# A change to a kernel

A Trainium2 kernel in Tile for eight cores. Each change is traced through the code before it is run; then its result is given, and at the end why.

## The inputs

From the reference program:

~~~python
kernel_name = 'mk_hybrid_d1_jaxref_r8_eeeca3'
~~~

The reference program's inputs, by name, type and shape, before any split over the cores:

~~~text
L0_attn_a_x: bfloat16 [4, 1024, 128]
L0_attn_a_wq: bfloat16 [128, 128]
L0_attn_a_aq: bfloat16 [16, 128]
L0_attn_a_bq: bfloat16 [128, 16]
L0_attn_a_wk: bfloat16 [128, 128]
L0_attn_a_ak: bfloat16 [16, 128]
L0_attn_a_bk: bfloat16 [128, 16]
L0_attn_a_wv: bfloat16 [128, 128]
L0_attn_a_av: bfloat16 [16, 128]
L0_attn_a_bv: bfloat16 [128, 16]
L0_attn_a_wo: bfloat16 [128, 128]
L0_attn_a_ao: bfloat16 [16, 128]
L0_attn_a_bo: bfloat16 [128, 16]
L0_attn_b_Wq: bfloat16 [128, 128]
L0_attn_b_bq: bfloat16 [128]
L0_attn_b_Wkd: bfloat16 [128, 64]
L0_attn_b_bkd: bfloat16 [64]
L0_attn_b_Wku: bfloat16 [32, 256]
L0_attn_b_bku: bfloat16 [256]
L0_attn_b_Wo: bfloat16 [128, 128]
L0_attn_b_bo: bfloat16 [128]
L0_ffn_router_w: bfloat16 [8, 128]
L0_ffn_w1: bfloat16 [8, 512, 128]
L0_ffn_w2: bfloat16 [8, 128, 512]
~~~

## The kernel

This version passes the check below.

~~~python
import math
import ml_dtypes
import numpy as np
import concourse.bass as bass
from concourse import mybir
BF = mybir.dt.bfloat16
F32 = mybir.dt.float32
U32 = mybir.dt.uint32
ACT = mybir.ActivationFunctionType
ALU = mybir.AluOpType
ET = mybir.EngineType
D = 128
H = 16
EPS = 1e-5
SCALE = 1.0 / math.sqrt(8.0)
KB = 1024
LOW, HIGH = 1e-20, 1e30
def input_shard_spec():
    return {"L0_attn_a_x": (("core_a", "core_b"), None, None)}
class Lane:
    def __init__(self):
        self.q = []
        self.due = 0.0
class Side:
    def __init__(self):
        self.lanes = [Lane(), Lane()]
        self.now = 0.0
    def add(self, gen, lane=0):
        ln = self.lanes[lane]
        if not ln.q:
            ln.due = self.now
        ln.q.append(gen)
    def step(self, lane=0):
        ln = self.lanes[lane]
        while ln.q:
            try:
                ln.due = max(ln.due, self.now) + next(ln.q[0])
                return True
            except StopIteration:
                ln.q.pop(0)
        return False
    def advance(self, dt):
        self.now += dt
        for i, ln in enumerate(self.lanes):
            while ln.q and ln.due <= self.now:
                self.step(i)
    def until(self, cond):
        while not cond():
            a = self.step(0)
            b = self.step(1)
            assert a or b
    def drain(self):
        while self.step(0) or self.step(1):
            pass
def kernel(tc, ins, outs):
    nc = tc.nc
    out = outs[0]
    groups = [list(range(8))]
    bf = ml_dtypes.bfloat16
    eye = np.eye(128, dtype=bf)
    hm = np.zeros((128, 16), np.float32)
    for p in range(128):
        hm[p, p // 8] = 1.0
    kk = np.arange(128)[:, None]
    qq = np.arange(64)[None, :]
    dm = np.stack([(kk <= 2 * qq + p) for p in range(2)]).astype(bf)
    qp_np = np.stack([256.0 * np.arange(4)[None, :] + 2 * np.arange(128)[:, None] + a for a in range(2)])
    qp_d = nc.inline_tensor(qp_np.astype(np.float32), name="qp_c")
    ki_d = nc.inline_tensor(np.broadcast_to(np.arange(1024, dtype=np.float32), (128, 1024)).copy(), name="ki_c")
    eye_d = nc.inline_tensor(eye, name="eye_c")
    hm_d = nc.inline_tensor(hm, name="hm_c")
    dm_d = nc.inline_tensor(dm, name="dm_c")
    with (
        tc.sbuf_pool(name="cst", bufs=1) as cst,
        tc.sbuf_pool(name="wk", bufs=2) as wk,
        tc.sbuf_pool(name="pp", bufs=1) as pp,
        tc.psum_pool(name="ps", bufs=1) as ps,
    ):
        cnt = {"big": 0, "hp": 0, "y": 0}
        def big():
            i = cnt["big"] % 3
            cnt["big"] += 1
            return ps.tile([128, 1024], F32, name=f"big{i}", offset=i * 4 * KB)
        def hpt():
            i = cnt["hp"] % 2
            cnt["hp"] += 1
            return ps.tile([128, 1024], F32, name=f"hp{i}", offset=i * 4 * KB)
        def yt():
            i = cnt["y"] % 3
            cnt["y"] += 1
            return ps.tile([128, 2, 128], F32, name=f"y{i}", offset=(4 + i) * 2 * KB)
        def acct():
            return ps.tile([128, 2, H, 9], F32, name="acc", offset=12 * KB)
        def misc(shape, dt):
            return ps.tile(shape, dt, name="misc", offset=14 * KB)
        def pro(i, shape, dt):
            return ps.tile(shape, dt, name=f"pro{i}", offset=i * 2 * KB)
        SP, AC, PL = nc.sync, nc.scalar, nc.gpsimd
        xin = ins["L0_attn_a_x"]
        xk = cst.tile([128, 8, D], BF, name="xk")
        xv = xin[0].rearrange("(k p) d -> p k d", p=128)
        ident = cst.tile([128, 128], BF, name="ident")
        a4 = [cst.tile([64, 128], BF, name=f"a4_{i}") for i in range(2)]
        b4 = [cst.tile([128, 2, 32], BF, name=f"b4_{i}") for i in range(2)]
        w4 = cst.tile([128, 4, 128], BF, name="w4")
        hmt = cst.tile([128, 16], F32, name="hmt")
        dmt = cst.tile([128, 64], BF, name="dmt")
        xo = cst.tile([128, 4, D], BF, name="xo")
        warm = cst.tile([128, 512], BF, name="warm")
        names = ["q", "k", "v", "o"]
        for b in b4:
            nc.vector.memset(b[:], 0.0)
        nc.vector.memset(warm[:], 0.0)
        def ld(eng, dst, src):
            eng.dma_start(out=dst, in_=src)
        def ldw(eng, i):
            ld(eng, w4[:, i, :], ins[f"L0_attn_a_w{names[i]}"][:, :])
        def lda(eng, i):
            ld(eng, a4[i // 2][32 * (i % 2) : 32 * (i % 2) + 16, :], ins[f"L0_attn_a_a{names[i]}"][:, :])
        def ldb(eng, i):
            ld(eng, b4[i // 2][:, i % 2, 0:16], ins[f"L0_attn_a_b{names[i]}"][:, :])
        par_pe = nc.tensor.partition_id() % 2
        nc.scalar.preload_act_table_set("natural_log_exp_and_others")
        ld(SP, xk[:, 4:8, :], xv[:, 4:8, :])
        ld(AC, ident[:], eye_d[:, :])
        ldb(PL, 0)
        ldb(PL, 1)
        ldw(SP, 0)
        lda(AC, 0)
        ldw(SP, 1)
        lda(AC, 1)
        ld(SP, hmt[:], hm_d[:, :])
        ld(AC, xk[:, 0:4, :], xv[:, 0:4, :])
        ldb(PL, 2)
        ldb(PL, 3)
        ldw(SP, 2)
        lda(AC, 2)
        par = nc.sync.partition_id() % 2
        ld(SP, dmt[:], dm_d[bass.ds(par, 1), :, :].rearrange("a p f -> p (a f)"))
        ldw(SP, 3)
        lda(SP, 3)
        xov = xin[0].rearrange("(t p a) d -> a p t d", p=128, a=2)
        ld(SP, xo[:], xov[bass.ds(par, 1)].rearrange("a p t d -> (a p) t d"))
        qpos = cst.tile([128, 4], F32, name="qpos")
        ld(SP, qpos[:], qp_d[bass.ds(par, 1), :, :].rearrange("a p t -> p (a t)"))
        rw = cst.tile([8, 128], BF, name="rw")
        ld(SP, rw[:], ins["L0_ffn_router_w"][:, :])
        w1t = cst.tile([128, 1, 4096], BF, name="w1t")
        w2t = cst.tile([128, 4, 1024], BF, name="w2t")
        nc.sync.dma_start_transpose(out=w1t[:], in_=ins["L0_ffn_w1"][:, :, :].rearrange("e f d -> (e f) d"))
        nc.sync.dma_start_transpose(out=w2t[:], in_=ins["L0_ffn_w2"][:, :, :].rearrange("e d f -> (e d) f"))
        wqb = cst.tile([128, 128], BF, name="wqb")
        ld(SP, wqb[:], ins["L0_attn_b_Wq"][:, :])
        wkd = cst.tile([128, 64], BF, name="wkd")
        ld(SP, wkd[:], ins["L0_attn_b_Wkd"][:, :])
        wku = cst.tile([65, 256], BF, name="wku")
        ld(SP, wku[0:32, :], ins["L0_attn_b_Wku"][:, :])
        ld(SP, wku[32:64, :], ins["L0_attn_b_Wku"][:, :])
        ld(SP, wku[64:65, :], ins["L0_attn_b_bku"][None, :])
        wob = cst.tile([128, 128], BF, name="wob")
        ld(SP, wob[:], ins["L0_attn_b_Wo"][:, :])
        bqb = cst.tile([128, 1], BF, name="bqb")
        ld(SP, bqb[:], ins["L0_attn_b_bq"][:, None])
        bkb = cst.tile([128, 1], BF, name="bkb")
        ld(SP, bkb[:], ins["L0_attn_b_bku"][0:128][:, None])
        bkd = cst.tile([64, 1], BF, name="bkd")
        ld(SP, bkd[:], ins["L0_attn_b_bkd"][:, None])
        bob = cst.tile([1, 128], BF, name="bob")
        ld(SP, bob[:], ins["L0_attn_b_bo"][None, :])
        ones1 = cst.tile([1, 128], BF, name="ones1")
        mhalf = cst.tile([128, 8], F32, name="mhalf")
        econ = cst.tile([128, 2], F32, name="econ")
        iot = cst.tile([128, 8], F32, name="iot")
        bkdf = cst.tile([64, 1], F32, name="bkdf")
        ones128 = cst.tile([128, 128], BF, name="ones128")
        cxs = cst.tile([128, 4, H, 8], BF, name="cxs")
        okc = [cst.tile([128, 2], BF, name=f"okc{i}") for i in range(2)]
        bad = [cst.tile([128, 1], U32, name=f"bad{i}") for i in range(2)]
        xTs = [cst.tile([128, 256], BF, name=f"xT{i}") for i in range(2)]
        combs = [cst.tile([128, 2, 8], F32, name=f"comb{i}") for i in range(2)]
        bkbf = cst.tile([128, 1], F32, name="bkbf")
        epst = cst.tile([128, 1], F32, name="epst")
        p0 = [pp.tile([128, 4, 256], BF, name=f"p0_{i}") for i in range(4)]
        p1 = [pp.tile([128, 4, 256], BF, name=f"p1_{i}") for i in range(3)]
        p2 = [pp.tile([128, 8, 128], BF, name=f"p2_{i}") for i in range(2)]
        p3 = [pp.tile([128, 16, 128], BF, name=f"p3_{i}") for i in range(1)]
        va = [cst.tile([128, 8, H, 9], BF, name=f"va{i}") for i in range(2)]
        qm = cst.tile([128, H, 512], BF, name="qm")
        kt = [cst.tile([128, 8, 128], BF, name=f"kt{i}") for i in range(2)]
        xr = [cst.tile([128, 2, D], F32, name=f"xr{i}") for i in range(2)]
        gla = [cst.tile([64, 8, 256], BF, name=f"gla{i}") for i in range(2)]
        gl = [cst.tile([65, 4, 64, 2], BF, name=f"gl{i}") for i in range(2)]
        x3 = [cst.tile([128, 2, D], F32, name=f"x3_{i}") for i in range(2)]
        bT = [cst.tile([64, 128], BF, name=f"bT{i}") for i in range(2)]
        weff = cst.tile([128, 4, 128], BF, name="weff")
        rT = cst.tile([128, 8], BF, name="rT")
        xnT = cst.tile([128, 1024], BF, name="xnT")
        qt = cst.tile([128, 512], BF, name="qt")
        sched = tc.manual_schedule(engines={ET.PE, ET.Activation, ET.DVE, ET.Pool})
        sched.__enter__()
        nc.vector.memset(epst[:], EPS)
        nc.gpsimd.memset(va[0][:, :, :, 8:9], 1.0)
        for t in p1:
            nc.gpsimd.memset(t[:, :, 0:64], 0.0)
        for t in p3:
            nc.gpsimd.memset(t[:, :, 0:64], 0.0)
        def init_late():
            nc.gpsimd.memset(mhalf[:], -0.5)
            nc.gpsimd.memset(econ[:], math.e)
            for e in range(8):
                nc.gpsimd.memset(iot[:, e : e + 1], float(e))
            nc.gpsimd.memset(va[1][:, :, :, 8:9], 1.0)
            for g in gl:
                nc.gpsimd.memset(g[64:65], 1.0)
            nc.gpsimd.memset(ones1[:], 1.0)
            nc.gpsimd.tensor_copy(bkdf[:], bkd[:])
            nc.gpsimd.tensor_copy(bkbf[:], bkb[:])
            nc.gpsimd.memset(ones128[:], 1.0)
        lnt = []
        for g in range(2):
            lnt.append((
                cst.tile([128, 4, 6], F32, name=f"sta{g}"), cst.tile([128, 4, 2], F32, name=f"mva{g}"),
                cst.tile([128, 4], F32, name=f"rsa{g}"), cst.tile([128, 4, D], BF, name=f"xna{g}"),
            ))
        def ln_stats(g):
            st, mv, rs, xn = lnt[g]
            for t in range(4):
                nc.vector.bn_stats(st[:, t, :], xk[:, 4 * g + t, :])
                if t:
                    nc.vector.bn_aggr(mv[:, t - 1, :], st[:, t - 1, :])
                yield
            nc.vector.bn_aggr(mv[:, 3, :], st[:, 3, :])
        def ln_rstd(g):
            st, mv, rs, xn = lnt[g]
            nc.scalar.activation(rs[:], mv[:, :, 1], ACT.Ln, bias=epst[:])
            nc.scalar.activation(rs[:], rs[:], ACT.Exp, scale=-0.5)
        def ln_norm(g, t):
            st, mv, rs, xn = lnt[g]
            nc.vector.tensor_scalar(
                xn[:, t, :], xk[:, 4 * g + t, :], mv[:, t, 0:1], rs[:, t : t + 1], op0=ALU.subtract, op1=ALU.mult
            )
        def weights_a(i, pt):
            k = 32 * (i % 2)
            nc.tensor.matmul(pt, lhsT=w4[:, i, :], rhs=ident[:], start=True, stop=False)
            nc.tensor.matmul(
                pt, lhsT=a4[i // 2][k : k + 16, :], rhs=bT[i // 2][k : k + 16, :], start=False, stop=True
            )
        def q_proj(g, pt):
            nc.tensor.matmul(
                pt, lhsT=weff[:, 0, :],
                rhs=xnT[:, 512 * g : 512 * g + 512].rearrange("p (j a) -> p a j", a=2)[
                    :, bass.ds(par_pe, 1), :
                ].rearrange("p a j -> p (a j)"),
                start=True, stop=True,
            )
        def mask_q(src, h0, h1, half):
            for h in range(h0, h1):
                nc.vector.tensor_scalar(
                    qm[:, h, 256 * half : 256 * half + 256], src, hmt[:, h : h + 1], None, op0=ALU.mult
                )
        def mask_pool(src, h0, h1, half):
            nc.gpsimd.tensor_tensor(
                qm[:, h0:h1, 256 * half : 256 * half + 256],
                src.unsqueeze(1).to_broadcast([128, h1 - h0, 256]),
                hmt[:, h0:h1].unsqueeze(2).to_broadcast([128, h1 - h0, 256]), op=ALU.mult,
            )
        def v_proj(g, pt):
            for k in range(4):
                nc.tensor.matmul(
                    pt[:, k, :], lhsT=xnT[:, 128 * (4 * g + k) : 128 * (4 * g + k) + 128], rhs=weff[:, 2, :],
                    start=True, stop=True,
                )
        def b_t(i, pt):
            nc.tensor.matmul(pt, lhsT=b4[i][:].rearrange("p a b -> p (a b)"), rhs=ident[:], start=True, stop=True)
        wm = pro(6, [128, 512], F32)
        def warmup(n):
            for i in range(n):
                nc.tensor.matmul(wm[:, 0:128], lhsT=warm[:, 0:128], rhs=warm[:, 0:128], start=True, stop=True)
        warmup(28)
        list(ln_stats(1))
        ln_rstd(1)
        bps = pro(0, [64, 128], F32)
        b_t(0, bps[:])
        nc.scalar.mul(bT[0][:], bps[:], 1.0 / 16.0)
        wps = [pro(i, [128, 128], F32) for i in (1, 2, 3)]
        for i in range(2):
            weights_a(i, wps[i][:])
        nc.scalar.copy(weff[:, 0, :], wps[0][:])
        nc.scalar.copy(weff[:, 1, :], wps[1][:])
        tp = pro(4, [128, 4, 128], BF)
        for t in range(4):
            ln_norm(1, t)
            nc.tensor.transpose(tp[:, t, :], lnt[1][3][:, t, :], ident[:])
        ls0 = ln_stats(0)
        next(ls0)
        next(ls0)
        nc.vector.tensor_copy(xnT[:, 512:1024], tp[:].rearrange("p n f -> p (n f)"))
        bps = pro(0, [64, 128], F32)
        b_t(1, bps[:])
        nc.scalar.mul(bT[1][:], bps[:], 1.0 / 16.0)
        warmup(4)
        qp = pro(5, [128, 256], F32)
        q_proj(1, qp[:])
        kp = misc([128, 512], F32)
        nc.tensor.matmul(kp[:], lhsT=weff[:, 1, :], rhs=xnT[:, 512:1024], start=True, stop=True)
        weights_a(2, wps[2][:])
        next(ls0)
        nc.vector.tensor_copy(qt[:, 256:512], qp[:])
        nc.scalar.copy(kt[0][:, 4:8, :].rearrange("p k s -> p (k s)"), kp[:])
        nc.scalar.copy(weff[:, 2, :], wps[2][:])
        list(ls0)
        ln_rstd(0)
        warmup(6)
        mask_pool(qt[:, 256:512], 12, 16, 1)
        done = set()
        def start_v():
            vp = misc([128, 4, 128], F32)
            v_proj(1, vp)
            nc.scalar.copy(va[0][:, 4:8, :, 0:8], vp[:].rearrange("p k (h d) -> p k h d", h=H))
        def startup2():
            yield 0.6
            tp = misc([128, 4, 128], BF)
            for t in range(0, 4, 2):
                ln_norm(0, t)
                ln_norm(0, t + 1)
                yield 0.8
            for t in range(4):
                nc.tensor.transpose(tp[:, t, :], lnt[0][3][:, t, :], ident[:])
            yield 0.5
            nc.vector.tensor_copy(xnT[:, 0:512], tp[:].rearrange("p n f -> p (n f)"))
            yield 0.7
            kp = misc([128, 512], F32)
            nc.tensor.matmul(kp[:], lhsT=weff[:, 1, :], rhs=xnT[:, 0:512], start=True, stop=True)
            yield 0.5
            nc.vector.tensor_copy(kt[0][:, 0:4, :].rearrange("p k s -> p (k s)"), kp[:])
            yield 0.5
            vp = misc([128, 4, 128], F32)
            v_proj(0, vp)
            yield 0.5
            nc.vector.tensor_copy(va[0][:, 0:4, :, 0:8], vp[:].rearrange("p k (h d) -> p k h d", h=H))
            done.add("kv0")
            yield 0.6
            qp = misc([128, 256], F32)
            q_proj(0, qp[:])
            yield 0.6
            nc.vector.tensor_copy(qt[:, 0:256], qp[:])
            for h in range(4, 16, 4):
                mask_pool(qt[:, 0:256], h, h + 4, 0)
            init_late()
            for h in range(0, 4, 2):
                yield 0.6
                mask_q(qt[:, 0:256], h, h + 2, 0)
            done.add("q0")
            yield 0.6
            wps = misc([128, 128], F32)
            weights_a(3, wps[:])
            yield 0.6
            nc.vector.tensor_copy(weff[:, 3, :], wps[:])
            yield 0.6
            rps = misc([128, 8], F32)
            nc.tensor.matmul(rps[:], lhsT=rw[:], rhs=ident[0:8, 0:8], start=True, stop=True)
            yield 0.6
            nc.vector.tensor_copy(rT[:], rps[:])
            yield 0.6
        pc = [0, 0, 0, 0]
        def diag_units(half):
            u = []
            for r in range(4):
                nh = (4, 4, 8, 16)[r]
                for g in range(16 // nh):
                    u.append((half, 4 * half + r, r, range(nh * g, nh * g + nh)))
            return u
        def full_units():
            return [(1, kb, None, range(4 * g, 4 * g + 4)) for g in range(4) for kb in range(4)]
        def exact(ktt, vat):
            kio = wk.tile([128, 1024], F32, name="kio", bufs=1)
            nc.sync.dma_start(out=kio[:], in_=ki_d[:, :])
            with tc.For_i(0, 4, 1) as t:
                with tc.For_i(0, 16, 1) as h:
                    sc = wk.tile([128, 1024], F32, name="xsc", bufs=1)
                    nc.vector.tensor_scalar(
                        sc[:], kio[:], qpos[:, bass.ds(t, 1)], -1e30, op0=ALU.is_gt, op1=ALU.mult
                    )
                    ql = qm[:, bass.ds(h, 1), bass.ds(t * 128, 128)].rearrange("p a n -> p (a n)")
                    for c in range(2):
                        sp = misc([128, 512], F32)
                        nc.tensor.matmul(
                            sp[:], lhsT=ql, rhs=ktt[:, 4 * c : 4 * c + 4, :].rearrange("p k s -> p (k s)"),
                            start=True, stop=True,
                        )
                        nc.vector.tensor_tensor(
                            sc[:, 512 * c : 512 * c + 512], sp[:], sc[:, 512 * c : 512 * c + 512], op=ALU.add
                        )
                    m = wk.tile([128, 2], F32, name="xm", bufs=1)
                    nc.vector.tensor_reduce(m[:, 0:1], sc[:], axis=mybir.AxisListType.X, op=ALU.max)
                    nc.vector.tensor_scalar(m[:, 0:1], m[:, 0:1], -SCALE, None, op0=ALU.mult)
                    pr = wk.tile([128, 1024], BF, name="xp", bufs=1)
                    nc.scalar.activation(
                        pr[:], sc[:], ACT.Exp, scale=SCALE, bias=m[:, 0:1], accum_out=m[:, 1:2]
                    )
                    tp = misc([128, 8, 128], BF)
                    for k in range(8):
                        nc.tensor.transpose(tp[:, k, :], pr[:, 128 * k : 128 * k + 128], ident[:])
                    prT = wk.tile([128, 8, 128], BF, name="xpT", bufs=1)
                    nc.vector.tensor_copy(prT[:], tp[:])
                    op = misc([128, 8], F32)
                    for k in range(8):
                        nc.tensor.matmul(
                            op[:], lhsT=prT[:, k, :],
                            rhs=vat[:, k, bass.ds(h, 1), 0:8].rearrange("p a d -> p (a d)"),
                            start=(k == 0), stop=(k == 7),
                        )
                    nc.vector.reciprocal(m[:, 1:2], m[:, 1:2])
                    nc.vector.tensor_scalar(
                        cxs[:, bass.ds(t, 1), bass.ds(h, 1), :].rearrange("p a b d -> p (a b d)"), op[:],
                        m[:, 1:2], None, op0=ALU.mult,
                    )
        def fill(pt, n):
            for i in range(n):
                nc.tensor.matmul(pt[:, 0:128], lhsT=warm[:, 0:128], rhs=warm[:, 0:128], start=True, stop=True)
        def attention(ktt, vat, side, after, before):
            units = diag_units(1) + full_units() + diag_units(0)
            n_u = len(units)
            sps, pts, accs = {}, {}, {}
            def views(u, sp):
                half, kb, r, heads = u
                nh = len(heads)
                if r == 1:
                    v = sp[:].rearrange("p (b f) -> p b f", b=2)[:, :, 0:384].rearrange("p b (j n) -> p b j n", j=2)
                    return v, (lambda j: v[:, j // 2, j % 2, :])
                v = sp[:].rearrange("p (j n) -> p j n", j=nh)
                return v, (lambda j: v[:, j, :])
            def scores(i):
                half, kb, r, heads = units[i]
                n = 256 if r is None else 256 - 64 * r
                before(i, units[i])
                sp = sps[i] = big()
                _, sv = views(units[i], sp)
                hi = 256 * half + 256
                for j, h in enumerate(heads):
                    nc.tensor.matmul(sv(j), lhsT=ktt[:, kb, :], rhs=qm[:, h, hi - n : hi], start=True, stop=True)
            def softexp(i):
                half, kb, r, heads = units[i]
                nh = len(heads)
                sp = sps.pop(i)
                v, _ = views(units[i], sp)
                ty = r or 0
                pool = (p0, p1, p2, p3)[ty]
                pt = pts[i] = pool[pc[ty] % len(pool)]
                pc[ty] += 1
                if ty == 1:
                    o = pt[:, :, 64:256].rearrange("p (b j) n -> p b j n", b=2)
                    dg = pt[:, :, 64:128]
                elif ty == 3:
                    o = pt[:, :, 64:128]
                    dg = o
                else:
                    o = pt[:]
                    dg = pt[:, :, 0:64]
                nc.scalar.activation(o, v, ACT.Exp, scale=SCALE)
                if r is not None:
                    nc.vector.tensor_tensor(
                        dg, dg, dmt[:].unsqueeze(1).to_broadcast([128, nh, 64]), op=ALU.mult
                    )
            def av(i):
                half, kb, r, heads = units[i]
                pt = pts.pop(i)
                last = i + 1 == n_u or units[i + 1][0] != half
                first = half not in accs
                if first:
                    accs[half] = acct()
                acc = accs[half]
                for j, h in enumerate(heads):
                    if (r or 0) < 2:
                        blocks = [(0, pt[:, j, 0:128]), (1, pt[:, j, 128:256])]
                    else:
                        blocks = [(1, pt[:, j, :])]
                    for t, ap in blocks:
                        nc.tensor.matmul(
                            acc[:, t, h, :], lhsT=ap, rhs=vat[:, kb, h, :],
                            start=first, stop=last, skip_group_check=True,
                        )
                        first = False
                if last:
                    after(half, acc)
            scores(0)
            scores(1)
            for i in range(n_u):
                dt = 0.24 if units[i][2] == 1 else 0.3
                softexp(i)
                side.advance(dt)
                if i + 2 < n_u:
                    scores(i + 2)
                side.advance(dt)
                if i >= 1:
                    av(i - 1)
                if i == n_u - 2:
                    fill(big(), 14)
                side.advance(dt)
            av(n_u - 1)
        def post_attn(n, half, acc, wo_ap, res, bias):
            rc = wk.tile([128, 2, H, 1], F32, name="rc")
            nc.vector.reciprocal(rc[:], acc[:, :, :, 8:9])
            cx = wk.tile([128, 2, H, 8], BF, name="cx")
            nc.vector.tensor_tensor(
                cx[:], acc[:, :, :, 0:8], rc[:].to_broadcast([128, 2, H, 8]), op=ALU.mult
            )
            ok = wk.tile([128, 2, H, 1], F32, name="ok")
            nc.vector.tensor_scalar(ok[:], acc[:, :, :, 8:9], HIGH, None, op0=ALU.is_le)
            nc.vector.scalar_tensor_tensor(
                ok[:], acc[:, :, :, 8:9], LOW, ok[:], op0=ALU.is_ge, op1=ALU.mult
            )
            side.add(range_check(n, half, ok), 1)
            return project(half, cx[:], wo_ap, res, bias)
        def range_check(n, half, ok):
            yield 0.9
            with nc.allow_low_precision("zeros and ones"):
                nc.vector.tensor_reduce(
                    okc[n][:, half : half + 1], ok[:].rearrange("p t h o -> p (t h o)"), axis=mybir.AxisListType.X,
                    op=ALU.min,
                )
            yield 0.7
            if half == 0:
                fp = yt()
                nc.tensor.matmul(fp[:, 0, 0:2], lhsT=ones128[:], rhs=okc[n][:], start=True, stop=True)
                yield 0.4
                nc.vector.tensor_scalar(
                    bad[n][:], fp[:, 0, 0:1], fp[:, 0, 1:2], 255.5, op0=ALU.add, op1=ALU.is_lt
                )
                yield 0.2
        def project(half, cx, wo_ap, res, bias):
            yield 0.9
            tp = misc([128, 2, 128], BF)
            for t in range(2):
                nc.tensor.transpose(tp[:, t, :], cx[:, t].rearrange("p h d -> p (h d)"), ident[:])
            yield 0.4
            cT = wk.tile([128, 2, 128], BF, name="cT")
            nc.vector.tensor_copy(cT[:], tp[:])
            yield 0.4
            yp = misc([128, 2, 128], F32)
            for t in range(2):
                if bias is not None:
                    nc.tensor.matmul(yp[:, t, :], lhsT=ones1[:], rhs=bias, start=True, stop=False)
                nc.tensor.matmul(yp[:, t, :], lhsT=cT[:, t, :], rhs=wo_ap, start=bias is None, stop=True)
            yield 0.4
            nc.vector.tensor_tensor(xr[half][:], yp[:], res, op=ALU.add)
            yield 0.5
        def ln_T(xt, dst, tag):
            st = wk.tile([128, 2, 6], F32, name=f"st{tag}")
            mv = wk.tile([128, 2, 2], F32, name=f"mv{tag}")
            rs = wk.tile([128, 2], F32, name=f"rs{tag}")
            xn = wk.tile([128, 2, D], BF, name=f"xn{tag}")
            for t in range(2):
                nc.vector.bn_stats(st[:, t, :], xt[:, t, :])
            for t in range(2):
                nc.vector.bn_aggr(mv[:, t, :], st[:, t, :])
            nc.vector.tensor_scalar(rs[:], mv[:, :, 1], EPS, None, op0=ALU.add)
            nc.gpsimd.tensor_tensor(rs[:], rs[:], mhalf[:, 0:2], op=ALU.pow)
            yield 2.0
            for t in range(2):
                nc.vector.tensor_scalar(
                    xn[:, t, :], xt[:, t, :], mv[:, t, 0:1], rs[:, t : t + 1], op0=ALU.subtract, op1=ALU.mult
                )
            yield 0.75
            tp = misc([128, 2, 128], BF)
            for t in range(2):
                nc.tensor.transpose(tp[:, t, :], xn[:, t, :], ident[:])
            yield 0.4
            nc.vector.tensor_copy(dst, tp[:].rearrange("p n f -> p (n f)"))
            yield 0.4
        def pre_moe(half, box):
            xT, comb = xTs[half], combs[half]
            yield from ln_T(xr[half], xT[:], "m")
            box.append((xT,))
            lp = misc([128, 2, 8], F32)
            for t in range(2):
                nc.tensor.matmul(lp[:, t, :], lhsT=xT[:, 128 * t : 128 * t + 128], rhs=rT[:], start=True, stop=True)
            yield 0.35
            mx = wk.tile([128, 2, 8], F32, name="mx")
            ix = wk.tile([128, 2, 8], U32, name="ix")
            dd = wk.tile([128, 2], F32, name="dd")
            ed = wk.tile([128, 2], F32, name="ed")
            for t in range(2):
                nc.vector.max(mx[:, t, :], lp[:, t, :])
            nc.vector.tensor_tensor(dd[:], mx[:, :, 1], mx[:, :, 0], op=ALU.subtract)
            nc.gpsimd.tensor_tensor(ed[:], econ[:], dd[:], op=ALU.pow)
            for t in range(2):
                nc.vector.max_index(ix[:, t, :], mx[:, t, :], lp[:, t, :])
            side.add(gates(mx, ix, ed, comb, box), 1)
            yield 0.1
        def gates(mx, ix, ed, comb, box):
            yield 0.7
            ixf = wk.tile([128, 2, 8], F32, name="ixf")
            nc.vector.tensor_copy(ixf[:], ix[:])
            o1 = wk.tile([128, 2, 8], F32, name="o1")
            oh = wk.tile([128, 2, 8], F32, name="oh")
            ib = iot[:].unsqueeze(1).to_broadcast([128, 2, 8])
            nc.vector.tensor_tensor(o1[:], ib, ixf[:, :, 0:1].to_broadcast([128, 2, 8]), op=ALU.is_equal)
            nc.vector.tensor_tensor(oh[:], ib, ixf[:, :, 1:2].to_broadcast([128, 2, 8]), op=ALU.is_equal)
            yield 0.5
            g = wk.tile([128, 2, 2], F32, name="g")
            nc.vector.tensor_tensor(oh[:], oh[:], ed[:].unsqueeze(2).to_broadcast([128, 2, 8]), op=ALU.mult)
            nc.vector.tensor_scalar(g[:, :, 1], ed[:], 1.0, None, op0=ALU.add)
            nc.vector.tensor_tensor(o1[:], o1[:], oh[:], op=ALU.add)
            nc.vector.reciprocal(g[:, :, 0], g[:, :, 1])
            yield 0.4
            nc.vector.tensor_tensor(comb[:], o1[:], g[:, :, 0:1].to_broadcast([128, 2, 8]), op=ALU.mult)
            box.append(comb)
            yield 0.2
        def moe(n, side, at_half, again, last=None):
            hps, hts, ys = {}, {}, {}
            def mm1(g, again=False):
                half, e = 1 - g // 8, g % 8
                if not again:
                    hps[g] = hpt()
                    side.until(lambda: boxes[half])
                for c in range(4):
                    nc.tensor.matmul(
                        hps[g][:, 256 * c : 256 * c + 256],
                        lhsT=w1t[:, 0, 512 * e + 128 * c : 512 * e + 128 * c + 128],
                        rhs=xTs[half][:], start=True, stop=True,
                    )
            def mm2(g):
                half, e = 1 - g // 8, g % 8
                hT = hts.pop(g)
                y = ys[g] = yt()
                for t in range(2):
                    if t:
                        side.advance(0.2)
                    for c in range(4):
                        nc.tensor.matmul(
                            y[:, t, :], lhsT=hT[:, c, 128 * t : 128 * t + 128], rhs=w2t[:, c, 128 * e : 128 * e + 128],
                            start=(c == 0), stop=(c == 3),
                        )
            def half_again():
                for g in range(8):
                    hT = hts[g] = wk.tile([128, 4, 256], BF, name="hT", bufs=3)
                    for c2 in range(2):
                        hp = misc([128, 512], F32)
                        for c in range(2):
                            f0 = 512 * g + 256 * c2 + 128 * c
                            nc.tensor.matmul(
                                hp[:, 256 * c : 256 * c + 256], lhsT=w1t[:, 0, f0 : f0 + 128], rhs=xTs[1][:],
                                start=True, stop=True,
                            )
                        nc.scalar.activation(
                            hT[:, 2 * c2 : 2 * c2 + 2, :], hp[:].rearrange("p (c n) -> p c n", c=2), ACT.Gelu
                        )
                    mm2(g)
                    combine(g)
            def combine(g):
                half, e = 1 - g // 8, g % 8
                y = ys.pop(g)
                side.until(lambda: len(boxes[half]) > 1)
                comb = combs[half]
                for t in range(2):
                    dst = xr[half][:, t, :]
                    if e == 7:
                        dst = x3[half][:, t, :] if last is None else last[half][t][:]
                    nc.vector.scalar_tensor_tensor(
                        dst, y[:, t, :], comb[:, t, e : e + 1], xr[half][:, t, :], op0=ALU.mult, op1=ALU.add
                    )
            mm1(0)
            mm1(1)
            fill(yt().rearrange("p a b -> p (a b)"), 4)
            for g in range(16):
                hp = hps.pop(g)
                hT = hts[g] = wk.tile([128, 4, 256], BF, name="hT", bufs=3)
                nc.scalar.activation(hT[:], hp[:].rearrange("p (c n) -> p c n", c=4), ACT.Gelu)
                side.advance(0.2)
                if g + 2 < 16:
                    mm1(g + 2)
                side.advance(0.3)
                if g - 1 in ys:
                    combine(g - 1)
                side.advance(0.1)
                mm2(g)
                side.advance(0.2)
                if g == 7:
                    combine(7)
                    side.drain()
                    flag = nc.values_load(bad[n][0:1, 0:1], min_val=0, max_val=1)
                    with tc.If(flag != 0):
                        again()
                        half_again()
                        mm1(8, again=True)
                        mm1(9, again=True)
                    at_half()
            if last is None:
                nc.scalar.preload_act_table_set("exp_and_others")
            combine(15)
        pair_v = nc.vector.partition_id() // 2
        side = Side()
        state = {"masks": 0, "kv": 0}
        def latent(half):
            x3T = wk.tile([128, 256], BF, name="x3T")
            yield from ln_T(x3[half], x3T[:], "b")
            lp = misc([64, 256], F32)
            nc.tensor.matmul(lp[:], lhsT=wkd[:], rhs=x3T[:], start=True, stop=True)
            yield 0.35
            gm = wk.tile([64, 256], BF, name="gm")
            qtb = wk.tile([128, 256], BF, name="qtb")
            def exchange():
                nc.scalar.activation(gm[:], lp[:], ACT.Gelu, bias=bkdf[:])
                cm = tc.collective(replica_groups=groups, shared_outs=[gla[half][:]], sems=1)
                cc = cm.__enter__()
                (recv,) = cc.sems
                n = cc.remote_dma_broadcast_einops(gla[half][:], gm[:], remote_sem=recv, repeat="R p f -> S p R f")
                cc.wait_inc(recv, n, acquire=[gla[half][:]])
                cm.__exit__(None, None, None)
            def kv():
                nc.vector.tensor_copy(
                    gl[half][0:64].rearrange("p k s a -> p a k s"),
                    gla[half][:].rearrange("p (c a) (k s) -> p c a k s", a=2, s=64)[
                        :, bass.ds(pair_v, 1)
                    ].rearrange("p c a k s -> p (c a) k s"),
                )
                yield 0.5
                kps = misc([128, 512], F32)
                nc.tensor.matmul(
                    kps[:], lhsT=wku[0:64, 0:128], rhs=gl[half][0:64].rearrange("p k s a -> p (k s a)"),
                    start=True, stop=True,
                )
                yield 0.4
                dst = kt[1][:, 4 * half : 4 * half + 4, :].rearrange("p k s -> p (k s)")
                if half:
                    nc.scalar.activation(dst, kps[:], ACT.Identity, bias=bkbf[:])
                else:
                    nc.vector.tensor_scalar(dst, kps[:], bkbf[:, 0:1], None, op0=ALU.add)
                yield 0.8
                vps = misc([128, 4, 128], F32)
                for k in range(4):
                    nc.tensor.matmul(
                        vps[:, k, :], lhsT=gl[half][:, k].rearrange("p s a -> p (s a)"), rhs=wku[:, 128:256],
                        start=True, stop=True,
                    )
                yield 0.5
                nc.vector.tensor_copy(
                    va[1][:, 4 * half : 4 * half + 4, :, 0:8], vps[:].rearrange("p k (h d) -> p k h d", h=H)
                )
                state["kv"] += 1
                yield 0.6
            def queries():
                qps = misc([128, 256], F32)
                nc.tensor.matmul(qps[:], lhsT=wqb[:], rhs=x3T[:], start=True, stop=True)
                yield 0.4
                nc.vector.tensor_scalar(qtb[:], qps[:], bqb[:, 0:1], None, op0=ALU.add)
                mask_pool(qtb[:], 12, 16, half)
                side.add(masks(half, qtb), 1)
                yield 0.1
            exchange()
            if half:
                yield 0.3
                yield from queries()
                yield 1.2
                yield from kv()
            else:
                yield 2.9
                yield from kv()
                yield from queries()
        def masks(half, qtb):
            for h in range(0, 12, 2):
                yield 0.4
                mask_q(qtb[:], h, h + 2, half)
                state["masks"] += 2
        om = [[cst.tile([128, 128], BF, name=f"om{i}{t}") for t in range(2)] for i in range(2)]
        ob = [[cst.tile([128, 8, 128], BF, name=f"ob{i}{t}") for t in range(2)] for i in range(2)]
        ov = out.rearrange("c (t p a) d -> t p c (a d)", p=128, a=2)
        def output(half):
            cm = tc.collective(replica_groups=groups, shared_outs=[ob[half][t][:] for t in range(2)], sems=2)
            cc = cm.__enter__()
            for t in range(2):
                n = cc.remote_dma_broadcast_einops(
                    ob[half][t][:], om[half][t][:], remote_sem=cc.sems[t], repeat="R p f -> S p R f"
                )
            for t in range(2):
                cc.wait_inc(cc.sems[t], n, acquire=[ob[half][t][:]])
            cm.__exit__(None, None, None)
            yield 0.5
            for t in range(2):
                eng = nc.scalar if half == 0 and t else nc.sync
                eng.dma_start(
                    out=ov[2 * half + t], in_=ob[half][t][:].rearrange("p (c a) d -> p c (a d)", a=2)
                )
            yield 0.5
        side.add(startup2())
        boxes = [[], []]
        def after_a(half, acc):
            side.add(post_attn(0, half, acc, weff[:, 3, :], xo[:, 2 * half : 2 * half + 2, :], None))
            side.add(pre_moe(half, boxes[half]))
        def before_a(i, unit):
            half, kb, r, heads = unit
            if i < 3:
                mask_q(qt[:, 256:512], 4 * i, 4 * i + 4, 1)
            if i == 2:
                start_v()
            if half == 1 and r is None:
                side.until(lambda: "kv0" in done)
            if half == 0:
                side.until(lambda: "q0" in done)
        attention(kt[0], va[0], side, after_a, before_a)
        def again_a():
            exact(kt[0], va[0])
            for half in range(2):
                cx = cxs[:, 2 * half : 2 * half + 2]
                side.add(project(half, cx, weff[:, 3, :], xo[:, 2 * half : 2 * half + 2, :], None))
                side.add(pre_moe(half, []))
            side.drain()
        moe(0, side, lambda: side.add(latent(1)), again_a)
        side.until(lambda: state["masks"] >= 4)
        side.add(latent(0))
        boxes = [[], []]
        def after_b(half, acc):
            side.add(post_attn(1, half, acc, wob[:], x3[half][:], bob[:]))
            side.add(pre_moe(half, boxes[half]))
        def before_b(i, unit):
            half, kb, r, heads = unit
            side.until(lambda: state["masks"] >= 12 * (1 - half) + min(heads[-1] + 1, 12))
            side.until(lambda: state["kv"] >= (2 if half == 0 or r is None else 1))
        attention(kt[1], va[1], side, after_b, before_b)
        def again_b():
            exact(kt[1], va[1])
            for half in range(2):
                cx = cxs[:, 2 * half : 2 * half + 2]
                side.add(project(half, cx, wob[:], x3[half][:], bob[:]))
                side.add(pre_moe(half, []))
            side.drain()
        moe(1, side, lambda: side.add(output(1)), again_b, om)
        side.drain()
        side.add(output(0))
        side.drain()
        sched.__exit__(None, None, None)
~~~

## The check

Each version is built for the chip and then run in the instruction-level simulator with its race detector on. The run must end, and the outputs must be finite and agree with the reference within bounds. A version can fail by a data race, a semaphore race, a deadlock, NaN or inf, wrong values, a read of memory that it has not written, or a refusal by the build. The simulator fills memory that was never written with NaN and refuses most reads of bytes that still belong to an earlier tile. Tile gives a tile its slot at its first write; tiles of one tag take their slots in the order in which the code first writes them, while other ready work may be reordered; a deadlock over slots is found when the kernel is built.

## Change 1, to the kernel above

~~~diff
--- before.py
+++ after.py
@@ -175,7 +175,9 @@
         ones128 = cst.tile([128, 128], BF, name="ones128")
         cxs = cst.tile([128, 4, H, 8], BF, name="cxs")
         okc = [cst.tile([128, 2], BF, name=f"okc{i}") for i in range(2)]
-        bad = [cst.tile([128, 1], U32, name=f"bad{i}") for i in range(2)]
+        bad = cst.tile([128, 2], BF, name="bad")
+        bads = cst.tile([128, 8, 2], BF, name="bads")
+        redo_u = cst.tile([1, 1], U32, name="redo_u")
         xTs = [cst.tile([128, 256], BF, name=f"xT{i}") for i in range(2)]
         combs = [cst.tile([128, 2, 8], F32, name=f"comb{i}") for i in range(2)]
         bkbf = cst.tile([128, 1], F32, name="bkbf")
@@ -525,8 +527,10 @@
                 nc.tensor.matmul(fp[:, 0, 0:2], lhsT=ones128[:], rhs=okc[n][:], start=True, stop=True)
                 yield 0.4
                 nc.vector.tensor_scalar(
-                    bad[n][:], fp[:, 0, 0:1], fp[:, 0, 1:2], 255.5, op0=ALU.add, op1=ALU.is_lt
-                )
+                    bad[:, n : n + 1], fp[:, 0, 0:1], fp[:, 0, 1:2], 255.5, op0=ALU.add, op1=ALU.is_lt
+                )
+                if n:
+                    done.add("checked")
                 yield 0.2
         def project(half, cx, wo_ap, res, bias):
             yield 0.9
@@ -607,13 +611,20 @@
             nc.vector.tensor_tensor(comb[:], o1[:], g[:, :, 0:1].to_broadcast([128, 2, 8]), op=ALU.mult)
             box.append(comb)
             yield 0.2
-        def moe(n, side, at_half, again, last=None):
+        def add_expert(y, half, e, last):
+            for t in range(2):
+                dst = xr[half][:, t, :]
+                if e == 7:
+                    dst = x3[half][:, t, :] if last is None else last[half][t][:]
+                nc.vector.scalar_tensor_tensor(
+                    dst, y[:, t, :], combs[half][:, t, e : e + 1], xr[half][:, t, :], op0=ALU.mult, op1=ALU.add
+                )
+        def moe(side, at_half, last=None):
             hps, hts, ys = {}, {}, {}
-            def mm1(g, again=False):
+            def mm1(g):
                 half, e = 1 - g // 8, g % 8
-                if not again:
-                    hps[g] = hpt()
-                    side.until(lambda: boxes[half])
+                hps[g] = hpt()
+                side.until(lambda: boxes[half])
                 for c in range(4):
                     nc.tensor.matmul(
                         hps[g][:, 256 * c : 256 * c + 256],
@@ -632,34 +643,13 @@
                             y[:, t, :], lhsT=hT[:, c, 128 * t : 128 * t + 128], rhs=w2t[:, c, 128 * e : 128 * e + 128],
                             start=(c == 0), stop=(c == 3),
                         )
-            def half_again():
-                for g in range(8):
-                    hT = hts[g] = wk.tile([128, 4, 256], BF, name="hT", bufs=3)
-                    for c2 in range(2):
-                        hp = misc([128, 512], F32)
-                        for c in range(2):
-                            f0 = 512 * g + 256 * c2 + 128 * c
-                            nc.tensor.matmul(
-                                hp[:, 256 * c : 256 * c + 256], lhsT=w1t[:, 0, f0 : f0 + 128], rhs=xTs[1][:],
-                                start=True, stop=True,
-                            )
-                        nc.scalar.activation(
-                            hT[:, 2 * c2 : 2 * c2 + 2, :], hp[:].rearrange("p (c n) -> p c n", c=2), ACT.Gelu
-                        )
-                    mm2(g)
-                    combine(g)
             def combine(g):
                 half, e = 1 - g // 8, g % 8
                 y = ys.pop(g)
                 side.until(lambda: len(boxes[half]) > 1)
-                comb = combs[half]
-                for t in range(2):
-                    dst = xr[half][:, t, :]
-                    if e == 7:
-                        dst = x3[half][:, t, :] if last is None else last[half][t][:]
-                    nc.vector.scalar_tensor_tensor(
-                        dst, y[:, t, :], comb[:, t, e : e + 1], xr[half][:, t, :], op0=ALU.mult, op1=ALU.add
-                    )
+                add_expert(y, half, e, last)
+                if g == 7:
+                    at_half()
             mm1(0)
             mm1(1)
             fill(yt().rearrange("p a b -> p (a b)"), 4)
@@ -676,16 +666,6 @@
                 side.advance(0.1)
                 mm2(g)
                 side.advance(0.2)
-                if g == 7:
-                    combine(7)
-                    side.drain()
-                    flag = nc.values_load(bad[n][0:1, 0:1], min_val=0, max_val=1)
-                    with tc.If(flag != 0):
-                        again()
-                        half_again()
-                        mm1(8, again=True)
-                        mm1(9, again=True)
-                    at_half()
             if last is None:
                 nc.scalar.preload_act_table_set("exp_and_others")
             combine(15)
@@ -766,9 +746,15 @@
         om = [[cst.tile([128, 128], BF, name=f"om{i}{t}") for t in range(2)] for i in range(2)]
         ob = [[cst.tile([128, 8, 128], BF, name=f"ob{i}{t}") for t in range(2)] for i in range(2)]
         ov = out.rearrange("c (t p a) d -> t p c (a d)", p=128, a=2)
-        def output(half):
-            cm = tc.collective(replica_groups=groups, shared_outs=[ob[half][t][:] for t in range(2)], sems=2)
+        def output(half, flags=False):
+            if flags:
+                side.until(lambda: "checked" in done)
+            outs_ = [ob[half][t][:] for t in range(2)] + ([bads[:]] if flags else [])
+            cm = tc.collective(replica_groups=groups, shared_outs=outs_, sems=len(outs_))
             cc = cm.__enter__()
+            if flags:
+                n = cc.remote_dma_broadcast_einops(bads[:], bad[:], remote_sem=cc.sems[2], repeat="R p f -> S p R f")
+                cc.wait_inc(cc.sems[2], n, acquire=[bads[:]])
             for t in range(2):
                 n = cc.remote_dma_broadcast_einops(
                     ob[half][t][:], om[half][t][:], remote_sem=cc.sems[t], repeat="R p f -> S p R f"
@@ -783,6 +769,53 @@
                     out=ov[2 * half + t], in_=ob[half][t][:].rearrange("p (c a) d -> p c (a d)", a=2)
                 )
             yield 0.5
+            if flags:
+                nc.vector.tensor_reduce(
+                    redo_u[:], bads[0:1].rearrange("p r n -> p (r n)"), axis=mybir.AxisListType.X, op=ALU.max
+                )
+        def redo():
+            def experts(half, last):
+                for e in range(8):
+                    hT = wk.tile([128, 4, 256], BF, name="hT", bufs=3)
+                    for c2 in range(2):
+                        hp = misc([128, 512], F32)
+                        for c in range(2):
+                            f0 = 512 * e + 256 * c2 + 128 * c
+                            nc.tensor.matmul(
+                                hp[:, 256 * c : 256 * c + 256], lhsT=w1t[:, 0, f0 : f0 + 128], rhs=xTs[half][:],
+                                start=True, stop=True,
+                            )
+                        nc.scalar.activation(
+                            hT[:, 2 * c2 : 2 * c2 + 2, :], hp[:].rearrange("p (c n) -> p c n", c=2), ACT.Gelu
+                        )
+                    y = yt()
+                    for t in range(2):
+                        for c in range(4):
+                            nc.tensor.matmul(
+                                y[:, t, :], lhsT=hT[:, c, 128 * t : 128 * t + 128],
+                                rhs=w2t[:, c, 128 * e : 128 * e + 128], start=(c == 0), stop=(c == 3),
+                            )
+                    add_expert(y, half, e, last)
+            for half in range(2):
+                mask_pool(qt[:, 256 * half : 256 * half + 256], 0, 16, half)
+            for n in range(2):
+                exact(kt[n], va[n])
+                for half in range(2):
+                    cx = cxs[:, 2 * half : 2 * half + 2]
+                    if n:
+                        side.add(project(half, cx, wob[:], x3[half][:], bob[:]))
+                    else:
+                        side.add(project(half, cx, weff[:, 3, :], xo[:, 2 * half : 2 * half + 2, :], None))
+                    side.add(pre_moe(half, []))
+                    side.drain()
+                    experts(half, om if n else None)
+                if n == 0:
+                    for half in range(2):
+                        side.add(latent(half))
+                        side.drain()
+            for half in range(2):
+                side.add(output(half))
+                side.drain()
         side.add(startup2())
         boxes = [[], []]
         def after_a(half, acc):
@@ -799,14 +832,7 @@
             if half == 0:
                 side.until(lambda: "q0" in done)
         attention(kt[0], va[0], side, after_a, before_a)
-        def again_a():
-            exact(kt[0], va[0])
-            for half in range(2):
-                cx = cxs[:, 2 * half : 2 * half + 2]
-                side.add(project(half, cx, weff[:, 3, :], xo[:, 2 * half : 2 * half + 2, :], None))
-                side.add(pre_moe(half, []))
-            side.drain()
-        moe(0, side, lambda: side.add(latent(1)), again_a)
+        moe(side, lambda: side.add(latent(1)))
         side.until(lambda: state["masks"] >= 4)
         side.add(latent(0))
         boxes = [[], []]
@@ -818,15 +844,11 @@
             side.until(lambda: state["masks"] >= 12 * (1 - half) + min(heads[-1] + 1, 12))
             side.until(lambda: state["kv"] >= (2 if half == 0 or r is None else 1))
         attention(kt[1], va[1], side, after_b, before_b)
-        def again_b():
-            exact(kt[1], va[1])
-            for half in range(2):
-                cx = cxs[:, 2 * half : 2 * half + 2]
-                side.add(project(half, cx, wob[:], x3[half][:], bob[:]))
-                side.add(pre_moe(half, []))
-            side.drain()
-        moe(1, side, lambda: side.add(output(1)), again_b, om)
+        moe(side, lambda: side.add(output(1, True)), om)
         side.drain()
         side.add(output(0))
         side.drain()
+        flag = nc.values_load(redo_u[0:1, 0:1], min_val=0, max_val=1)
+        with tc.If(flag != 0):
+            redo()
         sched.__exit__(None, None, None)
~~~

### Trace

1. The diff, in order.
- `bad` becomes one BF tile [128, 2]; `bads` is BF [128, 8, 2]; `redo_u` is U32 [1, 1].
- `range_check` writes column `n` of `bad` and marks `"checked"` for n = 1.
- `add_expert` is lifted out of `combine`; `moe` loses `n`, `again`, `half_again`, and the drain, load and `tc.If` at g = 7. `at_half` now runs inside `combine(7)`.
- `output` gains `flags`: a third semaphore and shared output, a broadcast of `bad`, a wait, and a reduce into `redo_u`.
- `redo()` recomputes both layers with four collectives, using tags `hT`, `kio`, `xsc`, PSUM `misc` and `y`.
- Both `again` functions go; one `values_load` and one `tc.If` stand at the end.

2. Who writes `bad` before it is sent? Column 0 comes from `range_check(0, 0, ok)`, column 1 from `range_check(1, 0, ok)`; both use `bad[:, n : n + 1]`. Each runs only for `half == 0`, the later half, after `okc[n]` has both columns (half 1 first, then half 0). The matmul by `ones128` puts the same total, 256 when good, on every partition, so row 0 carries the full answer. Test `is_lt 255.5` gives 0 or 1, exact in BF. The input and pointer scalar are in PSUM as before, with one tensor input, and the output is in SBUF at a 2-byte multiple, which the Trainium skill's SBUF page allows.

3. Can `side.until(lambda: "checked" in done)` re-enter the running generator? `output` is itself stepped from lane 0; if the condition were false, `step(0)` would call `next` on a generator already executing, a Python error. So the time matters.
- The last `av` adds `range_check(1, 0, ok)` to lane 1; its delays before the mark are 0.9 + 0.7 + 0.4 = 2.0.
- Each g trip in `moe` advances 0.2 + 0.3 + 0.1 + 0.2 (inside `mm2`) + 0.2 = 1.0. `combine(7)` is reached on trip g = 8, about 8.5 later.
- Lane 1 holds no long backlog: units with half = 0 need `state["masks"]` up to 24, so the masks are finished before the last unit, and each `gates` costs about 1.8.
The mark exists before `output(1, True)` is even added. The condition is true at its first evaluation, so nothing re-enters.

4. What left with the block at g = 7? It did `combine(7)`, a drain, the flag load, then `at_half()`. Now trip g = 8 runs `combine(7)` through `if g - 1 in ys`, and `add_expert` writes `x3[1]` or `om[1]` for e = 7 before `at_half()` is called, so `latent(1)` and `output(1, True)` find their source written. Trip 15 combines 14; `combine(15)` follows the loop. No expert is dropped or doubled.

5. Did the drain protect a PSUM slot?
- `y` slots rotate over three banks at 8, 10 and 12 KB. y(7) is read on trip 8 before `mm2(8)` takes a slot. `fp = yt()` from a range check is read 0.4 later, long before three more slots are taken.
- `misc` at 14 KB is used by lane 0 generators only, in FIFO order: `pre_moe(0)` precedes the added `latent(1)` or `output`. Lane 1's `gates` and `range_check` use none.
- `hp(8)` and `hp(9)` are issued on trips 6 and 7 with xT of half 0 ensured by `side.until(lambda: boxes[half])`, and are no longer recomputed.
No slot rested on the drain.

6. Lane waits after `moe(0)`: `side.until(lambda: state["masks"] >= 4)` can pass only once `latent(1)` has reached `queries()`, which for half 1 precedes `kv()`. `before_b` then demands kv ≥ 1, then 2, as before. Starting `latent(1)` one trip later changes no count.

7. The flag exchange. `outs_` has 3 entries and `sems=3`; indices 0, 1 for `ob`, 2 for `bads`. Each core issues `remote_dma_broadcast_einops(bads[:], bad[:], remote_sem=cc.sems[2], ...)` first, then `cc.wait_inc(cc.sems[2], n, acquire=[bads[:]])`. Could eight cores wait in a ring? Each sends before it waits, and the flags it sends, in `bad`, are local; so no ring forms over the flags. Then `n` is reassigned by the `om` broadcasts before their own waits, so the wrong count is never used. Semaphore 2 has one kind of increment. Shapes: `R p f -> S p R f` with 8 ranks and f = 2 fits [128, 8, 2].

8. The read: `nc.vector.tensor_reduce(redo_u[:], bads[0:1]...)` takes 16 BF elements on one partition to one U32. It follows the acquire of `bads`, and the final `side.drain()` guarantees that it is emitted before `values_load`. Does the builder's low-precision check bite? `range_check` wraps a reduction whose output is BF; here the output is a 4-byte type and the op is `max` of 0 or 1, so nothing is accumulated. The printed lines do not settle how that check treats U32; this remains the main build risk alongside step 9.

9. `tc.If` now contains collectives. May cores disagree? Every core reduces the same eight ranks' flags, so the branch is uniform. With ordinary inputs all sums lie between LOW and HIGH, flag 0, and the body is only built. Is the builder willing to put `tc.collective` in an If? The code shows no rule; `exact` with nested `For_i` was already in an If.

10. Is the body of `redo` sound? `mask_pool` refills `qm` from `qt`, which is kept; `kt[0]`, `va[0]`, `weff` and `xo` are also kept. `experts(half, None)` writes `x3[half]`; `latent` rewrites `gla`, `gl`, `kt[1]`, `va[1]` and `qm`. `om` and `ob` are refilled and `out` rewritten. `boxes` lists are fresh, with `side.drain()` running `gates` before `experts`. `hT` keeps shape and bufs = 3; each use is followed by its reads in order. `kio`, bufs = 1, is released between the two `exact` calls. SBUF growth is a few dozen bytes per partition.

11. Weighing: the riskiest new access is the remotely written `bads`, closed by `cc.wait_inc(... acquire=[bads[:]])`. The re-entry is closed by 2.0 against some 8.5. What remains is a possible build refusal, over the U32 reduce or the collectives within the If, which no printed line establishes. The forecast is a pass.

Verdict before the run: it passes the check (chance of passing: 66 in 100).

### Result

The version passed the check.

## Why change 1 passed

A near version read memory that it had not written, or went out of bounds:

~~~text
concourse.bass_interp.WorkerFailure: Worker process crashed during simulation: 1 (exit code 1), 2 (exit code 1), 3 (exit code 1), 4 (exit code 1), 5 (exit code 1), 6 (exit code 1), 7 (exit code 1), 8 (exit code 1)
Worker 1 raised RuntimeError: Attempt to read data for sbuf tensor x3_1_209 (id: 69) accessed memory that's uninitialized
(The other workers' errors are in this exception's `raised`, and on stderr.)
~~~

From that version to this one:

~~~diff
--- before.py
+++ after.py
@@ -649,4 +649,6 @@
                 side.until(lambda: len(boxes[half]) > 1)
                 add_expert(y, half, e, last)
+                if g == 7:
+                    at_half()
             mm1(0)
             mm1(1)
@@ -665,6 +667,4 @@
                 mm2(g)
                 side.advance(0.2)
-                if g == 7:
-                    at_half()
             if last is None:
                 nc.scalar.preload_act_table_set("exp_and_others")
~~~

The delicate place is where `latent(1)` starts. Its first instructions, in `ln_T`, read `x3[1]`, and only the e = 7 call of `add_expert` writes that tile. Here `at_half()` stands in `combine`, directly after `add_expert(y, half, e, last)`, so the generator is added only once the write has been emitted. The old kernel had the same protection: `combine(7)` came before `at_half()` in the g = 7 block.

The near version called `at_half()` at the end of trip 7, while expert 7 is combined on trip 8. There `side.advance(0.2)` and `side.advance(0.3)` both come before `combine(g - 1)`. `add` sets an empty lane's `due` to `now`, so the first advance can already step `latent(1)` into `bn_stats`. The message names `x3_1_209` as uninitialized; the only read of `x3[1]` that the code can emit before that write is that `bn_stats`. The deciding rule comes from the code: `side` issues in emission order and knows no data, so a consumer must be added after its producer is emitted, or queued behind it in the same lane, or held by a `side.until`.

In the second layer the same placing would let `output(1, True)` send `om` too early (not run).

The new exchange holds because `acquire=[bads[:]]` makes the later `tensor_reduce` wait for the count. Nothing printed shows whether `redo()` was taken.

On a chip. No chip run of this version is shown, and a pass in the simulator leaves that open.

The trace in hindsight. Step 4 decided it: `add_expert` writes `x3[1]` or `om[1]` before `at_half()` is called, which is exactly what the near version lacked.

Step 5 is false in "`misc` at 14 KB is used by lane 0 generators only": `start_v`, called from `before_a`, takes `misc` directly, as do `exact` and `experts`. During `moe` itself only lane 0 does, so the conclusion stands.

Step 7 is false in treating `cc.wait_inc` as a wait at which cores could block in a ring. By default it executes nothing and holds no engine; it only declares the count, and the later reads and writes of `bads` on this core wait for it. The conclusion that no ring forms stands.

Step 2 is loose in "puts the same total, 256 when good": the matmul leaves 128 in each of two columns, and the add in `tensor_scalar` makes 256.

The recounts agree: 2.0 before the mark, 1.0 a trip, 8.5 to `combine(7)`, 16 elements reduced. The result settles the build doubts of steps 8 and 9: the U32 reduce and the collectives inside `tc.If` were accepted. Step 10's `redo()` rests on code reading alone.

To carry over. When a software-pipelined loop loses a block that both finished a stage and started its consumer, check that the consumer is still added after the final write is emitted, counting the scheduler advances between the two.
